# A change to a kernel

A Trainium2 kernel in Tile for eight cores. Each change is traced through the code before it is run; then its result is given, and at the end why.

## The inputs

From the reference program:

~~~python
kernel_name = 'mk_adj_ffn_d1_adj_r2_b35186'
~~~

The reference program's inputs, by name, type and shape, before any split over the cores:

~~~text
x: bfloat16 [10000, 128]
adj: bfloat16 [10000, 10000]
L0_gnn_item_feat: bfloat16 [10000, 128]
L0_gnn_W_item: bfloat16 [128, 128]
L0_gnn_b_item: bfloat16 [128]
L0_gnn_W_user: bfloat16 [128, 128]
L0_gnn_b_user: bfloat16 [128]
L0_ffn_Wg: bfloat16 [128, 8]
L0_ffn_bg: bfloat16 [8]
L0_ffn_bias: bfloat16 [8]
L0_ffn_W1: bfloat16 [8, 128, 256]
L0_ffn_b1: bfloat16 [8, 256]
L0_ffn_W2: bfloat16 [8, 256, 128]
L0_ffn_b2: bfloat16 [8, 128]
~~~

## The kernel

This version passes the check below.

~~~python
from contextlib import ExitStack
import concourse.tile as tile
from concourse import bass, mybir
from concourse.expressions import smax
from concourse.libnrt import CoreAddress, get_dma_mask_from_physical, logical_to_physical_core_id
BF = mybir.dt.bfloat16
F32 = mybir.dt.float32
U32 = mybir.dt.uint32
ACTF = mybir.ActivationFunctionType
ALU = mybir.AluOpType
POOL = mybir.EngineType.Pool
R = 1264
PRE = 112
QW = 2496
Q3 = 8720
N = 10000
EPS = 1e-5
GROUPS = [[0, 1], [2, 3], [4, 5], [6, 7], [8], [9]]
UNITS = [(0, 10), (10, 10), (20, 10), (30, 10)]
def input_shard_spec():
    return {}
def kernel(tc, ins, outs):
    import numpy as np
    nc = tc.nc
    adj, x, F = ins["adj"], ins["x"], ins["L0_gnn_item_feat"]
    out = outs[0]
    pid = nc.sync.partition_id()
    rowN = nc.sync.snap(pid * R, min_val=0, max_val=7 * R)
    rowP = nc.sync.snap(smax(pid * R - PRE, 0), min_val=0, max_val=7 * R - PRE)
    pid_a = nc.scalar.partition_id()
    rowA = nc.scalar.snap(pid_a * R, min_val=0, max_val=7 * R)
    rowPA = nc.scalar.snap(smax(pid_a * R - PRE, 0), min_val=0, max_val=7 * R - PRE)
    with ExitStack() as es:
        cpool = es.enter_context(tc.sbuf_pool(name="const", bufs=1))
        apool = es.enter_context(tc.sbuf_pool(name="adjp", bufs=6))
        epool = es.enter_context(tc.sbuf_pool(name="edge", bufs=4))
        tpool = es.enter_context(tc.sbuf_pool(name="tp", bufs=6))
        wpool = es.enter_context(tc.sbuf_pool(name="work", bufs=3))
        ps_g = es.enter_context(tc.psum_pool(name="psg", bufs=2))
        ps_h = es.enter_context(tc.psum_pool(name="psh", bufs=2))
        ps_y = es.enter_context(tc.psum_pool(name="psy", bufs=2))
        ps_m = es.enter_context(tc.psum_pool(name="psm", bufs=2))
        es.enter_context(tc.manual_schedule())
        def C(shape, dt, name):
            return cpool.tile(shape, dt, name=name)
        id_d = nc.inline_tensor(np.eye(128, dtype=mybir.dt.np(BF)), name="ident_d")
        io_d = nc.inline_tensor(np.tile(np.arange(8, dtype=np.float32), (128, 1)), name="iota_d")
        ident = C([128, 128], BF, "ident")
        iota = C([128, 8], F32, "iota")
        xt = C([128, 10, 128], BF, "xt")
        w2 = C([128, 2, 128], BF, "w2")
        ft = C([128, 40, 260], BF, "ft")
        bi = C([128, 128], BF, "bi")
        bu = C([1, 128], BF, "bu")
        ones = C([1, 128], BF, "ones")
        zer = C([128, 130], BF, "zer")
        brow = C([8, 256], BF, "brow")
        b2 = C([8, 128], BF, "b2")
        wg = C([128, 8], BF, "wg")
        gb2 = C([128, 2, 8], BF, "gb2")
        gb = C([128, 8], F32, "gb")
        W1 = C([128, 8, 256], BF, "W1")
        W2 = C([128, 8, 256], BF, "W2")
        mhalf = C([128, 10], F32, "mhalf")
        nc.gpsimd.memset(mhalf[:], -0.5)
        nc.vector.memset(ft[:, :, 0:2], 1.0)
        nc.vector.memset(ft[:, :, 258:260], 1.0)
        nc.vector.memset(ft[96:120, 20, :], 0.0)
        nc.vector.memset(ones[:], 1.0)
        nc.vector.memset(zer[:], 0.0)
        recv = [C([128, 7, len(g) * 128], BF, f"recv{i}") for i, g in enumerate(GROUPS)]
        def urows(t):
            if t < 8:
                return (rowN + (t // 2) * 256 + t % 2, 2, 128)
            return (rowN + 1024, 1, 128) if t == 8 else (rowP, 1, 128)
        nc.scalar.dma_start(out=ident[:], in_=id_d[:, :])
        nc.scalar.dma_start(out=w2[:, 0, :], in_=ins["L0_gnn_W_item"][:, :])
        nc.scalar.dma_start(out=w2[:, 1, :], in_=ins["L0_gnn_W_user"][:, :])
        def load_f(q):
            b0, nb = UNITS[q]
            for a in range(4):
                n = 9 if (q == 3 and a < 3) else nb
                c0 = a * QW + b0 * 64 if (a < 3 or b0 < 20) else Q3 + (b0 - 20) * 64
                k = int(a == 3 and b0 == 20)
                nc.sync.dma_start(out=ft[32 * a:32 * a + 32, b0 + k:b0 + n, 2:258],
                                  in_=F[c0 + 64 * k:c0 + n * 64, :].rearrange("(b i t) d -> i b (t d)", i=32, t=2))
                if k:
                    nc.sync.dma_start(out=ft[120:128, b0, 2:258], in_=F[c0 + 48:c0 + 64, :].rearrange("(i t) d -> i (t d)", t=2))
        chunks = {}
        def load_part(t, q, w):
            at = apool.tile([128, 4, 1280], BF, name="at") if w == 2 else epool.tile([128, 4, 640], BF, name="ate")
            r0, step, cnt = urows(t)
            for k in range(w):
                chunks[t, q + k] = at[:, :, 640 * k:640 * k + 640]
            for a in range(4):
                n = w * 640 - (64 if (q + w == 4 and a < 3) else 0)
                c0 = a * QW + q * 640 if (a < 3 or q < 2) else Q3 + (q - 2) * 640
                src = adj[bass.ds(r0, 128, step=step) if step > 1 else bass.ds(r0, 128), c0:c0 + n]
                nc.sync.dma_start(out=at[32 * a:32 * a + 32, :, 0:n], in_=src.rearrange("(n u) j -> u n j", u=32))
        def load_chunk(t, c):
            if t in (0, 9):
                load_part(t, 2 * c, 1)
                load_part(t, 2 * c + 1, 1)
            else:
                load_part(t, 2 * c, 2)
        load_part(0, 0, 1)
        load_f(0)
        for k in range(4):
            nc.scalar.dma_start(out=xt[:, 2 * k:2 * k + 2, :], in_=x[bass.ds(rowA + 256 * k, 256), :].rearrange("(p j) d -> p j d", j=2))
        nc.scalar.dma_start(out=xt[:, 8, :], in_=x[bass.ds(rowA + 1024, 128), :])
        nc.scalar.dma_start(out=xt[:, 9, :], in_=x[bass.ds(rowPA, 128), :])
        for q in range(1, 4):
            load_part(0, q, 1)
            load_f(q)
        load_chunk(1, 0)
        load_chunk(1, 1)
        nc.gpsimd.dma_start(out=bi[:], in_=ins["L0_gnn_b_item"][None, :].broadcast_to([128, 128]))
        nc.gpsimd.dma_start(out=bu[:], in_=ins["L0_gnn_b_user"][None, :])
        nc.gpsimd.dma_start(out=wg[:], in_=ins["L0_ffn_Wg"][:, :])
        nc.gpsimd.dma_start(out=gb2[:, 0, :], in_=ins["L0_ffn_bg"][None, :].broadcast_to([128, 8]))
        nc.gpsimd.dma_start(out=gb2[:, 1, :], in_=ins["L0_ffn_bias"][None, :].broadcast_to([128, 8]))
        nc.gpsimd.dma_start(out=iota[:], in_=io_d[:, :])
        nc.gpsimd.dma_start(out=brow[:], in_=ins["L0_ffn_b1"][:, :])
        nc.gpsimd.dma_start(out=b2[:], in_=ins["L0_ffn_b2"][:, :])
        WT = C([128, 2, 128], BF, "WT")
        p = ps_m.tile([128, 2, 128], BF, name="m_ps")
        for i in range(2):
            nc.tensor.transpose(p[:, i, :], w2[:, i, :], ident[:])
        nc.scalar.copy(out=WT[:], in_=p[:])
        b1T = C([128, 2, 8], F32, "b1T")
        xnT = C([128, 10, 128], BF, "xnT")
        def norm_stats(src, js, tag):
            nt = len(js)
            st = wpool.tile([128, nt, 6], F32, name=f"st{tag}")
            mv = wpool.tile([128, nt, 2], F32, name=f"mv{tag}")
            for i, j in enumerate(js):
                nc.vector.bn_stats(out=st[:, i, :], in_=src(j))
            for i in range(nt):
                nc.vector.bn_aggr(out=mv[:, i, :], in_=st[:, i, :])
            rs = wpool.tile([128, nt, 2], F32, name=f"rs{tag}")
            nc.gpsimd.tensor_scalar(out=mv[:, :, 1:2], in0=mv[:, :, 1:2], scalar1=EPS, scalar2=None, op0=ALU.add)
            nc.gpsimd.tensor_tensor(out=rs[:, :, 0:1], in0=mv[:, :, 1:2], in1=mhalf[:, 0:nt].unsqueeze(2), op=ALU.pow)
            nc.gpsimd.tensor_scalar(out=mv[:, :, 0:1], in0=mv[:, :, 0:1], scalar1=-1.0, scalar2=None, op0=ALU.mult)
            nc.gpsimd.tensor_tensor(out=rs[:, :, 1:2], in0=mv[:, :, 0:1], in1=rs[:, :, 0:1], op=ALU.mult)
            return rs
        def normalise(src, js, rs, tag):
            xn = wpool.tile([128, len(js), 128], BF, name=f"xn{tag}")
            for i, j in enumerate(js):
                nc.scalar.activation(out=xn[:, i, :], in_=src(j), func=ACTF.Identity, bias=rs[:, i, 1:2], scale=rs[:, i, 0:1])
            return xn
        def transpose_tiles(xn, n, dst):
            p = ps_m.tile([128, n, 128], BF, name="m_ps")
            for q in range(n):
                nc.tensor.transpose(p[:, q, :], xn[:, q, :], ident[:])
            nc.scalar.copy(out=dst, in_=p[:])
        def ln1_stages():
            st = []
            for js in ([0, 1, 2, 3], [4, 5, 6, 7], [8, 9]):
                d = {}
                def a(js=js, d=d):
                    d["rs"] = norm_stats(lambda j: xt[:, j, :], js, "a")
                def a2(js=js, d=d):
                    d["xn"] = normalise(lambda j: xt[:, j, :], js, d["rs"], "a")
                def b(js=js, d=d):
                    transpose_tiles(d["xn"], len(js), xnT[:, js[0]:js[-1] + 1, :])
                st.append((a, a2, b))
            def c():
                p = ps_m.tile([128, 2, 8], BF, name="m_ps")
                for k in range(2):
                    nc.tensor.transpose(p[:, k, :], brow[:, k:256:2], ident[0:8, 0:8])
                nc.scalar.copy(out=b1T[:], in_=p[:])
                nc.vector.tensor_add(out=gb[:], in0=gb2[:, 0, :], in1=gb2[:, 1, :])
            (s0, n0, t0), (s1, n1, t1), (s2, n2, t2) = st
            return [(s0, 0.0, 2.0), (s1, 0.0, 2.0), (n0, 0.0, 1.0), (s2, 0.0, 1.5), (t0, 0.25, 0.1), (n1, 0.0, 1.0),
                    (t1, 0.25, 0.5), (n2, 0.0, 0.8), (t2, 0.15, 0.1), (c, 0.1, 0.0)]
        cc = es.enter_context(tc.collective(replica_groups=[list(range(8))], shared_outs=[r[:] for r in recv], sems=len(GROUPS)))
        Ts = {}
        def transposes(t, q):
            at = chunks[t, q]
            T = tpool.tile([128, 10, 4, 64], BF, name="T")
            nb = 9 if q == 3 else 10
            nc.vector.transpose(T[:, 0:nb].rearrange("p b n u -> p n b u").bitcast(U32),
                                at[:, :, 0:nb * 64].rearrange("p n (b u) -> p n b u", u=64).bitcast(U32))
            if q == 3:
                nc.vector.transpose(T[96:128, 9].bitcast(U32), at[96:128, :, 576:640].bitcast(U32))
            Ts[t, q] = T
        Gs = {}
        def matmuls(t, q, half):
            T = Ts[t, q]
            if q == 0 and half == 0:
                Gs[t] = ps_g.tile([128, 130], F32, name="G")
                nc.tensor.matmul(Gs[t][:], lhsT=zer[:, 0:128], rhs=zer[:], start=True, stop=False)
            G = Gs[t]
            for b in range(5 * half, 5 * half + 5):
                p0 = 96 if (q == 3 and b == 9) else 0
                v = T[p0:128, b].rearrange("p n (u t) -> p (n u) t", t=2)
                last = q == 3 and b == 9
                nc.tensor.matmul(G[:, 0:129], lhsT=v[:, :, 0], rhs=ft[p0:128, 10 * q + b, 1:130], start=False, stop=False)
                nc.tensor.matmul(G[:, 1:130], lhsT=v[:, :, 1], rhs=ft[p0:128, 10 * q + b, 130:259], start=False, stop=last)
        gsum = {}
        def drain(t):
            gt = wpool.tile([128, 128], BF, name=f"gt{t % 2}")
            nc.scalar.copy(out=gt[:], in_=Gs[t][:, 1:129])
            s = wpool.tile([128, 1], F32, name=f"s{t % 2}")
            j2 = wpool.tile([128, 2], F32, name=f"sj{t % 2}")
            nc.scalar.activation(out=j2[:], in_=Gs[t][:, 0:130:129], func=ACTF.Copy, accum_out=s[:])
            gsum[t] = (gt, s)
        sent = {}
        def store(g, home, tgt):
            total = sum(bin(get_dma_mask_from_physical(logical_to_physical_core_id(home[0] + q, home[1]), tgt)).count("1") for q in range(1, 8))
            cc.wait_inc(cc.sems[g], total, acquire=[recv[g][:]])
            if g < 4:
                store_rows(R + 256 * g, 7, 256, recv[g][:])
            elif g == 4:
                store_rows(R + 1024, 7, 128, recv[g][:])
            else:
                store_rows(R - PRE, 7, 128, recv[g][0:PRE])
        def store_rows(r0, n, w, src):
            base = out[r0:N, :]
            dst = bass.AP(base.tensor, base.offset, [[w, src.shape[0]], [R * 128, n], [1, w]])
            nc.gpsimd.dma_start(out=dst, in_=src)
        def exchange(g, o):
            sent[g] = o
            for arm in tc.SwitchCoreId([POOL], n=128):
                r = arm.logical % 8
                home = arm.logical - r
                tgt = logical_to_physical_core_id(home, arm.node_id_4)
                if r:
                    peer = CoreAddress.from_physical(tgt)
                    mask = get_dma_mask_from_physical(arm.pa.phys, tgt)
                    cc.remote_dma(recv[g][:, r - 1, :], o[:].rearrange("p j d -> p (j d)"), remote_sem=cc.sems[g],
                                  pid=peer.pnc, routing_id=peer.rid, dma_engine_mask=mask)
                else:
                    if g == 0:
                        cc.wait_entry_barrier(synchronizes=[recv[0][:]])
                    if g < 4:
                        nc.gpsimd.dma_start(out=out[256 * g:256 * g + 256, :].rearrange("(p j) d -> p j d", j=2), in_=o[:])
                    elif g == 4:
                        nc.gpsimd.dma_start(out=out[1024:1152, :], in_=o[:, 0, :])
                    for q in ([g - 1] if 0 < g < 5 else [4, 5] if g == 5 else []):
                        store(q, (home, arm.node_id_4), tgt)
        def post_stages(g, final):
            js = GROUPS[g]
            nt = len(js)
            U = nt * 128
            d = {}
            W = wpool.tile
            def p1():
                p = ps_m.tile([128, nt, 128], BF, name="m_ps")
                for i, t in enumerate(js):
                    nc.tensor.transpose(p[:, i, :], gsum[t][0][:], ident[:])
                d["gT"] = W([128, nt, 128], BF, name="gT")
                nc.scalar.copy(out=d["gT"][:], in_=p[:])
            def p2():
                p = ps_m.tile([128, nt, 128], F32, name="m_ps")
                z = W([128, nt, 128], F32, name="z")
                d["x1"] = W([128, nt, 128], F32, name="x1")
                for i, t in enumerate(js):
                    nc.tensor.matmul(p[:, i, :], lhsT=xnT[:, t, :], rhs=WT[:, 1, :], start=True, stop=False)
                    nc.tensor.matmul(p[:, i, :], lhsT=ones[:], rhs=bu[:], start=False, stop=False)
                    nc.tensor.matmul(p[:, i, :], lhsT=d["gT"][:, i, :], rhs=WT[:, 0, :], start=False, stop=True)
                for i, t in enumerate(js):
                    nc.vector.scalar_tensor_tensor(out=z[:, i, :], in0=bi[:], scalar=gsum[t][1][:, 0:1], in1=p[:, i, :], op0=ALU.mult, op1=ALU.add)
                nc.vector.scalar_tensor_tensor(out=d["x1"][:], in0=z[:], scalar=0.0, in1=xt[:, js[0]:js[-1] + 1, :], op0=ALU.max, op1=ALU.add)
            def p3a():
                d["rs"] = norm_stats(lambda i: d["x1"][:, i, :], list(range(nt)), "b")
            def p3b():
                d["xn2"] = normalise(lambda i: d["x1"][:, i, :], list(range(nt)), d["rs"], "b")
            def p4():
                d["xT2"] = W([128, nt, 128], BF, name="xT2")
                transpose_tiles(d["xn2"], nt, d["xT2"][:])
            def p5():
                p = ps_m.tile([128, nt, 8], F32, name="m_ps")
                for i in range(nt):
                    nc.tensor.matmul(p[:, i, :], lhsT=d["xT2"][:, i, :], rhs=wg[:], start=True, stop=True)
                L = W([128, nt, 8], F32, name="L")
                nc.vector.tensor_tensor(out=L[:], in0=p[:], in1=gb[:].unsqueeze(1).broadcast_to([128, nt, 8]), op=ALU.add)
                M8 = d["M8"] = W([128, nt, 8], F32, name="M8")
                I8 = d["I8"] = W([128, nt, 8], U32, name="I8")
                for i in range(nt):
                    nc.vector.max(out=M8[:, i, :], in_=L[:, i, :])
                    nc.vector.max_index(out=I8[:, i, :], in_max=M8[:, i, :], in_values=L[:, i, :])
            def p6a():
                M8, I8 = d["M8"], d["I8"]
                ws = d["ws"] = W([128, nt, 4], F32, name="ws")
                nc.vector.tensor_sub(out=ws[:, :, 0:1], in0=M8[:, :, 1:2], in1=M8[:, :, 0:1])
                IF = W([128, nt, 2], F32, name="IF")
                nc.vector.tensor_copy(out=IF[:], in_=I8[:, :, 0:2])
                cb = d["cb"] = W([128, 2, nt, 8], F32, name="cb")
                nc.vector.tensor_tensor(out=cb[:], in0=iota[:].unsqueeze(1).unsqueeze(1).broadcast_to([128, 2, nt, 8]),
                                        in1=IF[:].rearrange("p n q -> p q n").unsqueeze(3).broadcast_to([128, 2, nt, 8]), op=ALU.is_equal)
            def p6b():
                ev = nc.vector if final else nc.gpsimd
                ws, cb = d["ws"], d["cb"]
                nc.scalar.activation(out=ws[:, :, 3:4], in_=ws[:, :, 0:1], func=ACTF.Sigmoid)
                nc.scalar.activation(out=ws[:, :, 2:3], in_=ws[:, :, 0:1], func=ACTF.Sigmoid, scale=-1.0)
                ev.tensor_tensor(out=cb[:], in0=cb[:], in1=ws[:, :, 2:4].rearrange("p n q -> p q n").unsqueeze(3).broadcast_to([128, 2, nt, 8]), op=ALU.mult)
                c = d["c"] = W([128, nt, 8], F32, name="c")
                ev.tensor_add(out=c[:], in0=cb[:, 0], in1=cb[:, 1])
                d["cbf"] = W([128, nt, 8], BF, name="cbf")
                ev.tensor_copy(out=d["cbf"][:], in_=c[:])
            def p7():
                p = ps_m.tile([8, nt, 128], BF, name="m_ps")
                for i in range(nt):
                    nc.tensor.transpose(p[:, i, :], d["cbf"][:, i, :], ident[:])
                d["cT"] = W([8, nt, 128], BF, name="cT")
                nc.scalar.copy(out=d["cT"][:], in_=p[:])
            def p8():
                p = ps_m.tile([128, nt, 128], F32, name="m_ps")
                for i in range(nt):
                    nc.tensor.matmul(p[:, i, :], lhsT=d["cT"][:, i, :], rhs=b2[:], start=True, stop=True)
                nc.vector.tensor_tensor(out=d["x1"][:], in0=d["x1"][:], in1=p[:], op=ALU.add)
            def ex(e):
                def run():
                    if e < 8:
                        ph = ps_h.tile([128, 2, U], F32, name="ph")
                        h = W([128, 2, U], BF, name="h")
                        for k in range(2):
                            nc.tensor.matmul(ph[:, k, :], lhsT=W1[:, e, k:256:2], rhs=d["xT2"][:].rearrange("p j u -> p (j u)"), start=True, stop=True)
                        for k in range(2):
                            nc.scalar.activation(out=h[:, k, :], in_=ph[:, k, :], func=ACTF.Relu, bias=b1T[:, k, e:e + 1], scale=1.0)
                        d["h", e] = h
                    if e > 0:
                        f = e - 1
                        h = d["h", f]
                        py = ps_y.tile([128, nt, 128], F32, name="py")
                        for i in range(nt):
                            for k in range(2):
                                nc.tensor.matmul(py[:, i, :], lhsT=h[:, k, 128 * i:128 * i + 128], rhs=W2[:, f, 128 * k:128 * k + 128], start=(k == 0), stop=(k == 1))
                        for i in range(nt):
                            c = d["c"][:, i, f:f + 1]
                            if final:
                                nc.vector.scalar_tensor_tensor(out=(d["o"] if f == 7 else d["x1"])[:, i, :], in0=py[:, i, :], scalar=c,
                                                               in1=d["x1"][:, i, :], op0=ALU.mult, op1=ALU.add)
                            else:
                                nc.scalar.activation(out=d["ys"][:, f, i, :], in_=py[:, i, :], func=ACTF.Copy, scale=c)
                return run
            def fin():
                if not final:
                    ys = d["ys"]
                    for w in (4, 2, 1):
                        nc.gpsimd.tensor_add(out=ys[:, 0:w], in0=ys[:, 0:w], in1=ys[:, w:2 * w])
                    nc.gpsimd.tensor_add(out=d["o"][:], in0=d["x1"][:], in1=ys[:, 0])
            def send():
                exchange(g, d["o"])
            def p56():
                if not final:
                    d["ys"] = W([128, 8, nt, 128], BF, name="ys")
                d["o"] = W([128, nt, 128], BF, name="o")
                p5()
                p6a()
            def p23():
                p2()
                p3a()
            k = nt / 2
            st = [(p1, 0.07 * nt, 0.5), (p23, 0.2 * nt, 1.8 + 0.6 * nt), (p3b, 0.0, 0.3 + 0.39 * nt), (p4, 0.07 * nt, 0.5), (p56, 0.05 * nt, 0.0),
                  (ex(0), 0.27 * k, 0.8), (p6b, 0.0, 1.2), (p7, 0.07 * nt, 0.3), (ex(1), 0.54 * k, 0.4), (p8, 0.07 * nt, 0.4)]
            st += [(ex(e), 0.54 * k, 0.3 + 0.9 * k) for e in range(2, 9)]
            return st + [(fin, 0.0, 0.0), (send, 0.0, 0.0)]
        hus = [(t, q, h) for t in range(10) for q in range(4) for h in range(2)]
        loads = [(t, c) for t in range(2, 10) for c in range(2)]
        active = [[1.0, ln1_stages()]]
        transposes(0, 0)
        transposes(0, 1)
        now, nu = 0.0, 0
        since = 0
        while hus or active:
            ready = [a for a in active if a[0] <= now]
            if hus and (not ready or since == 0):
                t, q, h = hus.pop(0)
                u = 4 * t + q
                if h == 0:
                    if u % 2 == 0 and loads:
                        load_chunk(*loads.pop(0))
                    if u == 2:
                        nc.sync.dma_start(out=W1[:], in_=ins["L0_ffn_W1"][:, :, :].rearrange("e d h -> d e h"))
                        nc.sync.dma_start(out=W2[:], in_=ins["L0_ffn_W2"][:, :, :].rearrange("e (p c) d -> p e (c d)", c=2))
                    if u + 2 < 40:
                        transposes((u + 2) // 4, (u + 2) % 4)
                matmuls(t, q, h)
                now += 0.69
                since = 1
                if q == 3 and h == 1:
                    drain(t)
                    g = next(i for i, js in enumerate(GROUPS) if t in js)
                    if t == GROUPS[g][-1]:
                        active.append([now + 0.5, post_stages(g, g >= 4)])
            else:
                if not ready:
                    ready = [min(active, key=lambda a: a[0])]
                    now = ready[0][0]
                a = ready[0]
                f, cost, lat = a[1].pop(0)
                f()
                now += cost
                a[0] = now + lat
                since = 1 if cost < 0.3 else 0
                if not a[1]:
                    active.remove(a)
~~~

## The check

Each version is built for the chip and then run in the instruction-level simulator with its race detector on. The run must end, and the outputs must be finite and agree with the reference within bounds. A version can fail by a data race, a semaphore race, a deadlock, NaN or inf, wrong values, a read of memory that it has not written, or a refusal by the build. The simulator fills memory that was never written with NaN and refuses most reads of bytes that still belong to an earlier tile. Tile gives a tile its slot at its first write; tiles of one tag take their slots in the order in which the code first writes them, while other ready work may be reordered; a deadlock over slots is found when the kernel is built.

## Change 1, to the kernel above

~~~diff
--- before.py
+++ after.py
@@ -15,7 +15,8 @@
 Q3 = 8720
 N = 10000
 EPS = 1e-5
-GROUPS = [[0, 1], [2, 3], [4, 5], [6, 7], [8], [9]]
+GROUPS = [[0], [1, 2], [3, 4], [5, 6], [7], [8], [9]]
+LAST = len(GROUPS) - 1
 UNITS = [(0, 10), (10, 10), (20, 10), (30, 10)]
 def input_shard_spec():
     return {}
@@ -35,7 +36,8 @@
         apool = es.enter_context(tc.sbuf_pool(name="adjp", bufs=6))
         epool = es.enter_context(tc.sbuf_pool(name="edge", bufs=4))
         tpool = es.enter_context(tc.sbuf_pool(name="tp", bufs=6))
-        wpool = es.enter_context(tc.sbuf_pool(name="work", bufs=3))
+        wpool = es.enter_context(tc.sbuf_pool(name="work", bufs=4))
+        ypool = es.enter_context(tc.sbuf_pool(name="ysum", bufs=2))
         ps_g = es.enter_context(tc.psum_pool(name="psg", bufs=2))
         ps_h = es.enter_context(tc.psum_pool(name="psh", bufs=2))
         ps_y = es.enter_context(tc.psum_pool(name="psy", bufs=2))
@@ -70,9 +72,10 @@
         nc.vector.memset(zer[:], 0.0)
         recv = [C([128, 7, len(g) * 128], BF, f"recv{i}") for i, g in enumerate(GROUPS)]
         def urows(t):
-            if t < 8:
-                return (rowN + (t // 2) * 256 + t % 2, 2, 128)
-            return (rowN + 1024, 1, 128) if t == 8 else (rowP, 1, 128)
+            if t == 9:
+                return (rowP, 1, 128)
+            js = next(js for js in GROUPS if t in js)
+            return (rowN + js[0] * 128 + t - js[0], len(js), 128)
         nc.scalar.dma_start(out=ident[:], in_=id_d[:, :])
         nc.scalar.dma_start(out=w2[:, 0, :], in_=ins["L0_gnn_W_item"][:, :])
         nc.scalar.dma_start(out=w2[:, 1, :], in_=ins["L0_gnn_W_user"][:, :])
@@ -105,10 +108,10 @@
                 load_part(t, 2 * c, 2)
         load_part(0, 0, 1)
         load_f(0)
-        for k in range(4):
-            nc.scalar.dma_start(out=xt[:, 2 * k:2 * k + 2, :], in_=x[bass.ds(rowA + 256 * k, 256), :].rearrange("(p j) d -> p j d", j=2))
-        nc.scalar.dma_start(out=xt[:, 8, :], in_=x[bass.ds(rowA + 1024, 128), :])
-        nc.scalar.dma_start(out=xt[:, 9, :], in_=x[bass.ds(rowPA, 128), :])
+        for js in GROUPS:
+            n = len(js)
+            src = x[bass.ds(rowPA if js[0] == 9 else rowA + js[0] * 128, 128 * n), :]
+            nc.scalar.dma_start(out=xt[:, js[0]:js[0] + n, :], in_=src.rearrange("(p j) d -> p j d", j=n))
         for q in range(1, 4):
             load_part(0, q, 1)
             load_f(q)
@@ -209,10 +212,9 @@
         def store(g, home, tgt):
             total = sum(bin(get_dma_mask_from_physical(logical_to_physical_core_id(home[0] + q, home[1]), tgt)).count("1") for q in range(1, 8))
             cc.wait_inc(cc.sems[g], total, acquire=[recv[g][:]])
-            if g < 4:
-                store_rows(R + 256 * g, 7, 256, recv[g][:])
-            elif g == 4:
-                store_rows(R + 1024, 7, 128, recv[g][:])
+            js = GROUPS[g]
+            if g < LAST:
+                store_rows(R + 128 * js[0], 7, 128 * len(js), recv[g][:])
             else:
                 store_rows(R - PRE, 7, 128, recv[g][0:PRE])
         def store_rows(r0, n, w, src):
@@ -233,11 +235,11 @@
                 else:
                     if g == 0:
                         cc.wait_entry_barrier(synchronizes=[recv[0][:]])
-                    if g < 4:
-                        nc.gpsimd.dma_start(out=out[256 * g:256 * g + 256, :].rearrange("(p j) d -> p j d", j=2), in_=o[:])
-                    elif g == 4:
-                        nc.gpsimd.dma_start(out=out[1024:1152, :], in_=o[:, 0, :])
-                    for q in ([g - 1] if 0 < g < 5 else [4, 5] if g == 5 else []):
+                    js = GROUPS[g]
+                    if g < LAST:
+                        rows = out[128 * js[0]:128 * (js[-1] + 1), :]
+                        nc.gpsimd.dma_start(out=rows.rearrange("(p j) d -> p j d", j=len(js)), in_=o[:])
+                    for q in ([g - 1] if g else []) + ([g] if g == LAST else []):
                         store(q, (home, arm.node_id_4), tgt)
         def post_stages(g, final):
             js = GROUPS[g]
@@ -318,7 +320,10 @@
                         for k in range(2):
                             nc.tensor.matmul(ph[:, k, :], lhsT=W1[:, e, k:256:2], rhs=d["xT2"][:].rearrange("p j u -> p (j u)"), start=True, stop=True)
                         for k in range(2):
-                            nc.scalar.activation(out=h[:, k, :], in_=ph[:, k, :], func=ACTF.Relu, bias=b1T[:, k, e:e + 1], scale=1.0)
+                            if final and k == 1 and e % 2:
+                                nc.vector.tensor_scalar(out=h[:, k, :], in0=ph[:, k, :], scalar1=b1T[:, k, e:e + 1], scalar2=0.0, op0=ALU.add, op1=ALU.max)
+                            else:
+                                nc.scalar.activation(out=h[:, k, :], in_=ph[:, k, :], func=ACTF.Relu, bias=b1T[:, k, e:e + 1], scale=1.0)
                         d["h", e] = h
                     if e > 0:
                         f = e - 1
@@ -345,7 +350,7 @@
                 exchange(g, d["o"])
             def p56():
                 if not final:
-                    d["ys"] = W([128, 8, nt, 128], BF, name="ys")
+                    d["ys"] = ypool.tile([128, 8, nt, 128], BF, name="ys")
                 d["o"] = W([128, nt, 128], BF, name="o")
                 p5()
                 p6a()
@@ -355,7 +360,7 @@
             k = nt / 2
             st = [(p1, 0.07 * nt, 0.5), (p23, 0.2 * nt, 1.8 + 0.6 * nt), (p3b, 0.0, 0.3 + 0.39 * nt), (p4, 0.07 * nt, 0.5), (p56, 0.05 * nt, 0.0),
                   (ex(0), 0.27 * k, 0.8), (p6b, 0.0, 1.2), (p7, 0.07 * nt, 0.3), (ex(1), 0.54 * k, 0.4), (p8, 0.07 * nt, 0.4)]
-            st += [(ex(e), 0.54 * k, 0.3 + 0.9 * k) for e in range(2, 9)]
+            st += [(ex(e), 0.54 * k, 0.2 + 0.5 * k) for e in range(2, 9)]
             return st + [(fin, 0.0, 0.0), (send, 0.0, 0.0)]
         hus = [(t, q, h) for t in range(10) for q in range(4) for h in range(2)]
         loads = [(t, c) for t in range(2, 10) for c in range(2)]
@@ -384,7 +389,7 @@
                     drain(t)
                     g = next(i for i, js in enumerate(GROUPS) if t in js)
                     if t == GROUPS[g][-1]:
-                        active.append([now + 0.5, post_stages(g, g >= 4)])
+                        active.append([now + 0.5, post_stages(g, g >= LAST - 1)])
             else:
                 if not ready:
                     ready = [min(active, key=lambda a: a[0])]
~~~

### Trace

**Step 1, the diff in order.**
- `GROUPS` grows from six groups to seven, with `[0]` alone first. `LAST` is 6. Users: `recv0..6`, `sems=len(GROUPS)`, `post_stages` and its trigger.
- `work` goes from 3 bufs to 4, and a new pool `ysum` has 2 bufs.
- `urows` takes base row and step from the group.
- The `xt` loads are issued per group on the scalar queue.
- `store` and `exchange` index `out` and `recv` by `js` and `LAST`.
- `ex` moves one Relu of every odd expert to VectorE when `final`.
- `ys` moves from `work` to `ypool`.
- Latency numbers of experts 2 to 8 shrink.
- `final` becomes `g >= LAST - 1`, so g = 5 and 6.

**Step 2, rows and groups.** Do adjacency, `x` and output agree on rows?
- Tile 0: `(rowN, 1, 128)`; `xt[:, 0:1]` takes rows 0..127 with j=1.
- Tiles 1 and 2: base 128 + 0 and 128 + 1, step 2; `xt[:, 1:3]` comes from 256 rows at 128 as `(p j)`, so partition p holds rows 128+2p and 129+2p. Output rows 128..383 use the same split.
- Tiles 5 and 6: base 640 and 641, step 2.
- Tiles 7 and 8: bases 896 and 1024, step 1. Tile 9 keeps `rowP` and `rowPA`.

In `store`, g=1 gives `store_rows(1264+128, 7, 256)`, matching `recv1` of 256 columns, and g=6 gives `R - PRE` with 112 partitions. The layouts agree.

**Step 3, waits and semaphores.** Home stores at g=0: none. At g=1: store 0. At g=5: store 4. At g=6: stores 5 and 6. Each of the seven semaphores is waited once, in `store(g)`, with a total over seven senders. `wait_entry_barrier` still stands at g=0. No two groups share a semaphore, so the counts hold.

**Step 4, SBUF space.**
- Large constants: ft 20800, xt 2560, xnT 2560, recv 17920, W1 and W2 8192, in all 52032. Small constants come to about 3360. Sum 55392.
- adjp 6 × 10240 = 61440, edge 4 × 5120 = 20480, tp 6 × 5120 = 30720. Sum 112640.
- One set of `work` tags, with small tags rounded to 32 bytes, is about 8064; times 4 is 32256.
- ysum is 2 × 8 × 2 × 128 × 2 bytes = 8192.

The total is 208480. The Trainium skill's SBUF page gives about 208 KiB usable, which is 212992 bytes. It fits with about 4.5 KB left.

**Step 5, the VectorE Relu.** `tensor_scalar` reads one PSUM tensor `ph[:, k, :]`, takes a `[128,1]` F32 pointer scalar and an immediate, and writes bf16 to SBUF. VectorE may read PSUM. Add then max with 0.0 equals Relu with bias. Nothing is wrong with the operand.

**Step 6, when group 0 starts.** Group 0 now needs only tile 0, while `xnT`, `b1T` and `gb` are written by `ln1_stages`. Are those stages emitted before group 0 reads? The order of emission is decided by the closing loop, so it is run by hand. The LN1 list is s0, s1, n0, s2, t0, n1, t1, n2, t2, c. The only writer of `xnT[:, 0, :]` is t0, through `transpose_tiles(d["xn"], len(js), xnT[:, js[0]:js[-1] + 1, :])`.
- now 0: nothing ready; half-units 0 and 1 bring now to 1.38.
- 1.38: LN1 (1.0) ready, `since` 1: s0, next at 3.38.
- Half-units 2, 3, 4: now 3.45. s1, next at 5.45.
- Half-units 5, 6, 7: now 5.52. Half-unit 7 is t=0, q=3, h=1: `drain(0)`. `t == GROUPS[g][-1]` is true for g=0, so `active` gains `[6.02, post_stages(0, False)]`.
- 5.52: LN1 ready: n0, next at 6.52. Post 0 is not ready.
- Half-unit 8: now 6.21. Post 0 ready: p1, cost 0.07, now 6.28, next at 6.78, `since` 1.
- LN1 waits for 6.52, so half-unit 9 runs: now 6.97, `since` 1.
- 6.97: both ready; LN1 is first in `active`: s2, cost 0, next at 8.47, `since` 1.
- 6.97: `ready` holds post 0 (6.78) and `since` is 1, so the else branch pops p23.

**Step 7, what p23 reads.** `p2` issues `lhsT=xnT[:, t, :]` with t=0. Emitted so far from LN1: s0, s1, n0, s2. None writes `xnT`; n0 writes only the work tile `xna`. Does another line fill `xnT`? `C([128, 10, 128], BF, "xnT")` is a bare allocation, and no memset or DMA names it. So the matmul's stationary operand has no producer before it in the code.

Could dependency tracking move t0 ahead? A read is tied to writes traced earlier; the later t0 would be ordered behind this read, not before it. The margins in the hand run are at least 0.07, so rounding does not alter the order.

**Step 8, the old grouping and what follows.** Before the change the first post stages were appended only after half-unit 15, past 11, when t0 had long been emitted.

Now the run continues. p23 leaves now 7.17 and post 0 at 9.57. Half-units 10 and 11 bring 8.55, where t0 is finally emitted. n1 comes at 9.49, p3b at 10.18, and t1 and p4 after half-unit 14. After half-unit 15, at 11.88, n2 runs and then p56. `p5` reads `gb[:]`, but `gb` is written only in c, which still stands behind t2. That is a second read before the first write. `b1T` has the same writer, so `ex(0)` rests on c as well.

**Step 9, the remaining places.**
- `ysum`: 2 slots serve g = 0 to 4 in order, each freed after `fin`; no wait that closes on itself shows in the printed lines.
- PSUM shapes: nt is at most 2 in post stages, so `ph` is at most 2 × 256 F32 = 2 KiB, one bank.

**Step 10, weighing.** Rows, semaphores, space and the moved Relu hold. The emission order does not. On every schedule the first matmul of `p2` for group 0 takes `xnT[:, 0, :]`, a constant tile that no earlier instruction has written; the `gb` read comes later. The forecast is a read of never-written memory, reported by the build or by the simulator at that operand. NaN spreading from it is the second reading of the same fault.

Verdict before the run: it reads memory that it has not written, or goes out of bounds (chance of passing: 3 in 100).

### Result

The version read memory that it had not written, or went out of bounds.

~~~text
concourse.bass_interp.WorkerFailure: Worker process crashed during simulation: 1 (exit code 1), 2 (exit code 1), 3 (exit code 1), 4 (exit code 1), 5 (exit code 1), 6 (exit code 1), 7 (exit code 1), 8 (exit code 1)
Worker 1 raised RuntimeError: Attempt to read data for sbuf tensor xnT_231 (id: 38) accessed memory that's uninitialized
(The other workers' errors are in this exception's `raised`, and on stderr.)
~~~

## Trying a fix

Steps 6 and 7 found this fault: the message's uninitialized `xnT_231` is the `xnT[:, 0, :]` that `p2` reads, emitted before `t0`. Step 8 adds `gb`, and `b1T` rests on `c` too. A repair must hold every post stage until the whole LN1 list has been emitted.

~~~diff
--- before.py
+++ after.py
@@ -366,4 +366,5 @@
         loads = [(t, c) for t in range(2, 10) for c in range(2)]
         active = [[1.0, ln1_stages()]]
+        norm = active[0][1]
         transposes(0, 0)
         transposes(0, 1)
@@ -371,5 +372,6 @@
         since = 0
         while hus or active:
-            ready = [a for a in active if a[0] <= now]
+            live = active[:1] if norm else active
+            ready = [a for a in live if a[0] <= now]
             if hus and (not ready or since == 0):
                 t, q, h = hus.pop(0)
@@ -393,5 +395,5 @@
             else:
                 if not ready:
-                    ready = [min(active, key=lambda a: a[0])]
+                    ready = [min(live, key=lambda a: a[0])]
                     now = ready[0][0]
                 a = ready[0]
~~~

While `norm` holds stages, only LN1 can be popped, so `xnT`, `b1T` and `gb` are all written before group 0 starts. By hand, `c` follows half-unit 19, and group 1 is appended after half-unit 23. Space is unchanged. The risk is overlap: group 0 runs later, beside group 1, but group 2 comes 16 half-units later, so two `ys` slots and four `work` slots should serve. A fault hidden behind the crash remains possible. Chance of passing: 84 in 100.

The patched version passed the check.

The pass confirms that the three edits remove the crash and that no second fault shows; the patched version was not run on a chip. The patch cures the fault by an order of emission that no longer rests on modelled times. "A repair must hold every post stage" is too strong: `p1` reads only `gsum` and `ident`. In group 0, `p2` to `p4` need only `t0` from LN1; `c` is needed first by `p5` and `ex(0)`. The patch therefore orders more than the fault asks: by hand, group 0's `p1` is emitted at 14.55 instead of 6.21, so the early start that the group `[0]` gave is taken back. The seven groups and the rest of change 1 stay.

## Why change 1 failed

The rule, from the message and the code: a matmul or VectorE read of a tile that its own core writes needs a write that comes earlier in program order. In the first kernel the grouping `[0, 1]` protected these lines: its stages were appended at 11.29, after `t0` at 8.97.

A chip would be harmed too (not run): the code places no write before that matmul, so leftover SBUF bytes would enter it.

The trace in hindsight. The forecast before the first run was right, and steps 6 and 7 decided it. The SBUF total of 208480 bytes in step 4 also recounts, leaving about 4,300.

The failing run settles the `xnT` read but not the second fault of step 8, since it stopped first. In the failing order the `gb` read in `p5`, and `b1T` in `ex(0)`, would precede `c` (not run). The patched version has neither: `c` is emitted at 14.45, and group 0's `p1` only after it, at 14.55. Step 7's statement that tracking ties a read only to earlier writes is borne out by the message.

To carry over. When a change lets a group of work start sooner in a loop that emits code by modelled times, replay the loop through the stages of that group and check, at each stage, that every tile it reads already has its writer emitted; here `gb` is first read some stages after `xnT`.
